# A change to a kernel

A Trainium2 kernel in raw Bass. Each change is traced through the code before it is run; then its result is given, and at the end why.

## The inputs

The reference program's inputs, by name, type and shape:

~~~text
x: float32 [64, 128, 160]
ctx_2048: float32 [64, 77, 256]
fside_S_0: float32 [128]
L0_xattn_a1_wq: float32 [160, 1280]
L0_xattn_a1_wk: float32 [160, 1280]
L0_xattn_a1_wv: float32 [160, 1280]
L0_xattn_a1_wo: float32 [1280, 160]
L0_xattn_a1_bo: float32 [160]
L0_xattn_a2_wq: float32 [160, 1280]
L0_xattn_a2_wk: float32 [256, 1280]
L0_xattn_a2_wv: float32 [256, 1280]
L0_xattn_a2_wo: float32 [1280, 160]
L0_xattn_a2_bo: float32 [160]
L0_xattn_ff_w1: float32 [160, 1280]
L0_xattn_ff_b1: float32 [1280]
L0_xattn_ff_w2: float32 [640, 160]
L0_xattn_ff_b2: float32 [160]
L0_xattn_ln1_g: float32 [160]
L0_xattn_ln1_b: float32 [160]
L0_xattn_ln2_g: float32 [160]
L0_xattn_ln2_b: float32 [160]
L0_xattn_ln3_g: float32 [160]
L0_xattn_ln3_b: float32 [160]
L1_xattn_W_q: float32 [160, 160]
L1_xattn_W_k: float32 [256, 160]
L1_xattn_W_v: float32 [256, 160]
L1_xattn_W_k_ip: float32 [256, 160]
L1_xattn_W_v_ip: float32 [256, 160]
L1_xattn_W_out: float32 [160, 160]
L1_xattn_b_out: float32 [160]
~~~

## The kernel

This version passes the check below. Parts that the changes do not touch are left out, as marked.

~~~python
import concourse.bass as bass
from concourse import mybir
from contextlib import ExitStack
def xattn_program(nc: bass.Bass, D, out: bass.AP):
    fp32 = mybir.dt.float32
    f32r = mybir.dt.float32r
    ALU = mybir.AluOpType
    ACT = mybir.ActivationFunctionType
    AX = mybir.AxisListType.X
    x_dram, ctx_dram = D["x"], D["ctx_2048"]
    B, N, C = x_dram.shape
    T, E = ctx_dram.shape[1:]
    H, DH = 20, 64
    INNER = H * DH
    FF = 4 * C
    GB = 4
    GROUPS = B // GB
    NP = H // 2
    HB = GB // 2
    HT = HB * 128
    U0 = NP * 2
    M = C - 128
    NIP = 4
    TT = T - NIP
# ... lines 25 to 29 left out
    RING = {"q": 3, "kc": 2, "vc": 2}
# ... lines 31 to 34 left out
    F = FF // 128
    STEP = 60
    L1_SLOT = [6, 7, 9, 10, 11, 13, 14, 15, 17, 18, 22, 26, 27, 29, 33, 37, 41, 45, 49, 53]
    LAST_L1_SLOT = list(range(4, 14)) + list(range(20, 30))
    L0_SLOT = [s for s in range(STEP) if s not in L1_SLOT]
    NORM_SLOT = {(0, 0): -12, (0, 1): -2, (1, 0): 25, (1, 1): 40, (2, 0): 52, (2, 1): 65, (3, 0): 60, (3, 1): 71}
# ... lines 41 to 48 stand in the diff
    CTX1_SLOT = {0: 59, 1: 65, 2: 82, 3: 89}
    LAST_CTX1_SLOT = {0: 58, 1: 65, 2: 80, 3: 85}
    ctx = ExitStack()
    with ctx:
        def sb(name, shape, dt=fp32):
            return ctx.enter_context(nc.sbuf_tensor(name, shape, dt))
# ... lines 55 to 57 left out
        q_slice = sb("q_slice", [128, RING["q"], 3, 128], f32r)
        q_split = nc.dram_tensor("q_split", [2, NP, 128, 3, 128], fp32, kind="Internal").ap()
        w_k0 = split_weights("w_k0", INNER)
        w_v0 = split_weights("w_v0", INNER)
        kc_slice = sb("kc_slice", [128, RING["kc"], 2, 2, 128], f32r)
        kc_split = nc.dram_tensor("kc_split", [NP, 128, 2, 2, 128], fp32, kind="Internal").ap()
        vc_slice = sb("vc_slice", [128, RING["vc"], 2, 2, 256], f32r)
# ... lines 65 to 76 stand in the diff
        ln_g = sb("ln_g", [128, 3, C])
        ln_b = sb("ln_b", [128, 3, C])
        bias = sb("bias", [128, 4, C])
        b_1 = sb("b_1", [128, 2 * FF // 128])
# ... lines 81 to 88 left out
        xres = sb("xres", [128, 3, HB, C])
# ... lines 90 to 101 left out
        qk = sb("qk", [128, 2, 3, HT])
        v_sb = sb("v_sb", [128, 2, HB, 4, DH])
        kx = [sb("kx0", [128, 2, 2, HB * T]), sb("kx1", [128, NP, 2, HB * T])]
        SE = sb("SE", [128, 4, 512])
# ... lines 106 to 110 left out
        later = sb("later", [128, 3, INNER])
# ... lines 112 to 118 left out
        q1st_full = sb("q1st", [128, 2 * W1 * HT], f32r)
# ... lines 120 to 139 left out
        PT = ctx.enter_context(nc.psum_tensor("PT", [128, 512], fp32))
# ... lines 141 to 185 stand in the diff
        PLAIN.append((w_2[:, :, :], D["L0_xattn_ff_w2"].rearrange("(p k) n -> k p n", k=128)))
        for w, t in (("L1_xattn_W_k_ip", w_kip), ("L1_xattn_W_v_ip", w_vip)):
            PLAIN.append((t[:, :, :], D[w].rearrange("(c k) n -> k c n", k=128)))
        PLAIN.append((w_out[:, :], D["L1_xattn_W_out"][0:128, :]))
        PLAIN.append((w_rest[96:128, :], D["L1_xattn_W_out"][128:C, :]))
        for k in range(3):
            EARLY.append((ln_g[:, k, :], D[f"L0_xattn_ln{k + 1}_g"].partition_broadcast(128)))
            EARLY.append((ln_b[:, k, :], D[f"L0_xattn_ln{k + 1}_b"].partition_broadcast(128)))
        for k, w in enumerate(("L0_xattn_a1_bo", "L0_xattn_a2_bo", "L0_xattn_ff_b2", "L1_xattn_b_out")):
            EARLY.append((bias[:, k, :], D[w].partition_broadcast(128)))
        EARLY.append((b_1[:, :], D["L0_xattn_ff_b1"].rearrange("(t p) -> p t", p=128)))
        EARLY.append((fside[:, :], D["fside_S_0"].rearrange("(p a) -> p a", a=1)))
# ... lines 198 to 241 stand in the diff
                steps = [0]
                def done(ins):
                    steps[0] += 1
                    ins.then_inc(setup_pool, 1)
                    pool.wait_ge(setup_pool, steps[0])
# ... lines 247 to 268 left out
                done(g.affine_select(out=own_head, in_=own_head, compare_op=ALU.is_ge, fill=0.0,
                                     base=NIP - 1, pattern=[[NIP, H], [0, D1]], channel_multiplier=-1))
                pk = pick[:, :, :].rearrange("p b (h n) -> p b h n", n=NIP)
                done(g.memset(pick[:, :, :], 0.0))
# ... lines 273 to 284 stand in the diff
                 "qk_done", "kc_done", "v_done",
# ... lines 286 to 289 left out
                 "qq_done", "n20_done", "d_chain", "tail_part", "sip_done", "sipe_done", "mask_done",
# ... lines 291 to 297 stand in the diff
                  ("vc", lambda name: name[0] == "v" and 2 * name[2] >= U0)]
        def l1_slots(g):
            return L1_SLOT if g < GROUPS - 1 else LAST_L1_SLOT
        UNIT_AT = {}
        for g in range(GROUPS):
# ... lines 303 to 313 left out
        FIRST, LAST = -STEP // 4, STEP * GROUPS + STEP
# ... lines 315 to 319 left out
        def slots(at):
            table = {}
            for t, what in at:
                table.setdefault(t, []).append(what)
            return lambda t: table.get(t, [])
        products_at = slots((product_slot(UNIT_AT[t]), UNIT_AT[t]) for t in sorted(UNIT_AT))
        outputs_at = slots((product_slot(UNIT_AT[t]) + OUT_LAG - PV_LAG, UNIT_AT[t]) for t in sorted(UNIT_AT))
        NORMS = sorted((STEP * g + s, g, k, h) for g in range(GROUPS) for (k, h), s in NORM_SLOT.items())
        NORM = {x[1:]: i for i, x in enumerate(NORMS)}
        REAL_NORM = {x[1:]: i for i, x in enumerate([y for y in NORMS if y[2] < 3])}
        norms_at = slots((x[0], x[1:]) for x in NORMS)
        preps_at = slots((STEP * g + PREP_SLOT[h], (g, h)) for g in range(GROUPS) for h in range(2))
# ... lines 332 to 340 stand in the diff
                           for g in range(GROUPS) for h in range(2) for w in range(W1)]
                          + [(STEP * g + K1_SLOT[1] + 1 + w, ("k1", g, 1, w)) for g in range(GROUPS) for w in range(W1)])
        late_at = slots(
            [(t, ("v", u[1], u[2] // 2)) for t, u in UNIT_AT.items() if u[0] == "l0" and u[2] % 2 == 0]
# ... lines 345 to 354 left out
        def qk_at(t):
            if l0_at(t + 2) is None:
                return []
            g, n = l0_at(t + 2)[1:]
            return [("qk", g, n)] + ([("kc", g, n - U0)] if U0 <= n < U0 + NP else [])
        JOBS = [j for t in range(FIRST, LAST) for j in qk_at(t) + late_at(t)]
        JOB = {name: n for n, name in enumerate(JOBS)}
        NTH, seen = {}, {}
        for name in JOBS:
            NTH[name] = seen[name[0]] = seen.get(name[0], 0) + 1
        SLICE = {}
        for name in JOBS:
            for kind, own in SLICED:
# ... lines 368 to 378 stand in the diff
                        "ctx1": "gv_done", "ipT": "ipT_done", "ip": "o1_done", "oT1": "o1T_done", "y": "y_done"}
            return S[freed_by[name[0]]], NTH[name]
        def bank(name):
            return PG[JOB[name] % len(PG)]
# ... lines 383 to 394 left out
        with nc.Block() as block:
# ... lines 396 to 400 left out
            def _(sp):
                def load_context(g, h):
                    if h == 0 and g >= 1:
                        sp.wait_ge(S["h_done"], NTH[("ff", g - 1, 2 * F - 1)])
                    elif h == 1:
                        sp.wait_ge(S["job_full"], JOB[("cT", g, 0)] + 1)
# ... lines 407 to 409 left out
                def store(g, b):
                    sp.wait_ge(S["y_done"], GB * g + b + 1)
                    sp.dma_start(out[GB * g + b], x1[:, b, :]).then_inc(S[f"out_done{b // HB}"], 16)
                def load_x(g, h):
                    g0, h0 = divmod(2 * g + h - 3, 2)
                    if g0 >= 0:
                        sp.wait_ge(S["down_added"], NTH[("down", g0, h0)])
                    sp.dma_start(x_of(g, h), x_dram[GB * g + HB * h:GB * g + HB * h + HB].rearrange("b n c -> n b c"))\
                        .then_inc(S[f"x_in{(2 * g + h) % 3}"], 16)
                def load_slice(kind, i):
# ... lines 420 to 452 stand in the diff
                        if kind == "q1":
                            sp.wait_ge(S["q1_done"], 2 * g + h + 1)
                            if g > 0:
                                sp.wait_ge(S["s_done"], PLACE[("l1", g - 1, W1 * (HB * h + HB) - 1)] + 1)
                            for k, src in enumerate((q1_hi, q1_lo, q1_hi)):
                                sp.dma_start(q1st[32 * k:32 * k + 32, h, w, :].bitcast(fp32), src[row:row + 32, r, :].bitcast(fp32))\
                                    .then_inc(S[f"q1_in{h}{w}"], 16)
                        else:
                            sp.wait_ge(S["k1_done"], 2 * g + 2)
                            if g > 0:
                                sp.wait_ge(S["kbd_done"], GB * W1 * g)
# ... lines 464 to 473 left out
                for h in range(2):
                    sp.wait_ge(S[f"out_done{h}"], 16 * HB * GROUPS)
            @block.tensor
            def _(pe):
# ... lines 478 to 497 left out
                def ctx_rows(ps, w, c0, n, b, rows):
                    for c in range(2):
                        for i, (hw, hc) in enumerate(SPLIT3):
                            last = mm(ps, cT[:, c, hc, TS * b:TS * b + rows], w[:, c, hw, c0:c0 + n],
                                      start=(c == 0 and i == 0), stop=(c == 1 and i == 2))
                    return last
# ... lines 504 to 510 stand in the diff
                    pe.wait_ge(S["nT_dve"], NORM[(g, k, h)] + 1)
                def job(name):
                    kind, g, i = name[0], name[1], name[-1]
                    if JOB[name] >= len(PG):
# ... lines 515 to 521 stand in the diff
                            for b in range(HB):
                                last = tr(ps[:, TS * (HB * c + b):TS * (HB * c + b + 1)],
                                          cin[:, b, 128 * c:128 * c + 128], ident[0:TS, 0:TS])
                    elif kind == "xT":
# ... lines 526 to 530 left out
                    elif kind == "qk":
# ... lines 532 to 537 stand in the diff
                            last = rows160(ps[:, HT:2 * HT], w_k0, 128 * p, h)
                    elif kind == "kc":
# ... lines 540 to 543 left out
                        last = ctx_cols(ps[:, 0:GB * TS], kc_slice[:, s, :, :, :], 0, 0, GB * TS)
                    elif kind == "v":
# ... lines 546 to 551 stand in the diff
                                last = rows160_out(o, w_v0, 128 * p, 256, h, b)
                            else:
                                last = ctx_rows(o, vc_slice[:, s, :, :, :], 0, 256, HB * h + b, T)
                    elif kind == "ff":
                        h, t = i // F, i % F
# ... lines 557 to 560 left out
                    elif kind == "down":
                        pe.wait_ge(S["h_done"], NTH[("ff", g, F * i + F - 1)])
# ... lines 563 to 604 left out
                    last.then_inc(S["job_full"], 1)
                def wo(g, n):
                    m, p = NL0 * g + n, n % NP
# ... lines 608 to 614 stand in the diff
                    for b in range(HB):
                        last = mm(PW[:, C * b:C * b + C], OTs[:, n % 2, 128 * b:128 * b + 128], w_o[n // U0][:, p, :],
                                  start=(p == 0 and b == 0), stop=(p == NP - 1), skip_group_check=True)
                    last.then_inc(S["wo_done"], 1)
                def scores(u):
# ... lines 620 to 626 left out
                    if layer == "l0":
# ... lines 628 to 630 left out
                        if n >= U0:
                            pe.wait_ge(S["kc_done"], NP * g + p + 1)
# ... lines 633 to 701 left out
            def _(act):
                a_ = nc.scalar.activation
                def take(name):
                    act.wait_ge(S["job_full"], JOB[name] + 1)
                    return bank(name)
                def job(name):
                    kind, g, i = name[0], name[1], name[-1]
                    if kind == "cT":
                        w = HB * TS
                        a_(cT[:, :, 0, w * i:w * i + w], take(name)[:, 0:2 * w].rearrange("p (c n) -> p c n", c=2),
                           ACT.Copy).then_inc(S["cT_act"], 1)
# ... lines 713 to 715 left out
                    elif kind == "qk":
                        ps = take(name)
                        last = a_(qk[:, i % 2, 0, :], ps[:, 0:HT], ACT.Copy, scale=SCALE0)
                        if i < U0:
                            for e in range(2):
                                last = a_(qk[DH * e:DH * e + DH, i % 2, 1 + e, :], ps[DH * e:DH * e + DH, HT:2 * HT],
                                          ACT.Copy)
# ... lines 723 to 728 stand in the diff
                                last = a_(kx[h][rows, i if h else i % 2, e, :].rearrange("p (b t) -> p b t", t=T),
                                          ps[rows, HB * TS * h:HB * TS * h + HB * TS].rearrange("p (b t) -> p b t", t=TS)[:, :, 0:T],
                                          ACT.Copy)
# ... lines 732 to 746 left out
                    elif kind == "k1":
# ... lines 748 to 752 left out
                        a_(k1_hi[:, r, :, TT:T], ps[:, GB * TS:GB * TS + GB * NIP].rearrange("p (b t) -> p b t", t=NIP),
                           ACT.Copy).then_inc(S["k1_hi"], 1)
# ... lines 755 to 761 left out
                    elif kind == "ipT":
                        a_(ipTs[:, :], take(name)[0:H * NIP, 0:128], ACT.Copy).then_inc(S["ipT_done"], 1)
                    elif kind == "oT1":
                        a_(o1T[:, :], take(name)[:, 0:256], ACT.Copy).then_inc(S["o1T_done"], 1)
                def ot_out(u):
# ... lines 767 to 771 left out
                    a_(OTs[:, n % 2, :], PVS[place % len(PVS)][:, 0:HT], ACT.Copy).then_inc(S["ots_done"], 1)
                def pt_out(u):
# ... lines 774 to 778 left out
                    a_(PTs[0:J, place % 3, :], PT[0:J, :], ACT.Copy).then_inc(S["pts_done"], 1)
# ... lines 780 to 794 left out
                def context_squares(g, h):
# ... lines 796 to 798 left out
                    for b in range(HB):
# ... lines 800 to 812 stand in the diff
                            ot_out(u)
                    if t in UNIT_AT:
                        exp(UNIT_AT[t])
                    for name in qk_at(t):
# ... lines 817 to 819 left out
                    for g, b, part in tails_at(t):
                        if part == 3:
                            act.wait_ge(S["sip_done"], GB * g + b + 1)
                            e = sip[:, b % 2, :, :]
                            a_(e, e, ACT.Exp).then_inc(S["sipe_done"], 1)
                    for g, h in preps_at(t):
# ... lines 826 to 833 stand in the diff
                chain = [0]
# ... lines 835 to 838 left out
                def take(name):
                    dve.wait_ge(S["job_full"], JOB[name] + 1)
# ... lines 841 to 847 stand in the diff
                    for b in range(HB):
# ... lines 849 to 886 left out
                def job(name):
# ... lines 888 to 899 left out
                    elif kind == "xT":
# ... lines 901 to 903 left out
                        v.tensor_tensor(nT[64:128, n, 1, :], ps[64:128, HT:2 * HT], nT[64:128, n, 1, :].bitcast(fp32),
                                        ALU.subtract).then_inc(S["nT_dve"], 1)
# ... lines 906 to 922 left out
                    elif kind == "k1":
# ... lines 924 to 927 left out
                        v.tensor_tensor(k1_lo[:, r, :, TT:T],
                                        ps[:, GB * TS:GB * TS + GB * NIP].rearrange("p (b t) -> p b t", t=NIP),
                                        k1_hi[:, r, :, TT:T].bitcast(fp32), ALU.subtract).then_inc(S["k1_done"], 1)
                    elif kind == "q1":
                        ps = take(name)
                        dve.wait_ge(S["q1_hi"], 2 * g + i + 1)
                        v.scalar_tensor_tensor(q1_lo[:, :, :].rearrange("p r n -> p (r n)"), ps[:, :], SCALE1,
                                               q1_hi[:, :, :].rearrange("p r n -> p (r n)").bitcast(fp32),
                                               ALU.mult, ALU.subtract).then_inc(S["q1_done"], 1)
# ... lines 937 to 955 left out
                def block_out(g, n):
                    dve.wait_ge(S["wo_done"], NL0 * g + n + 1)
                    dve.wait_ge(S["bias_added"], NORM[(g, n // U0, n // NP % 2)] + 1)
# ... lines 959 to 961 left out
                def softmax_in(u):
# ... lines 963 to 967 left out
                    if layer == "l1":
                        b, w = n // W1, n % W1
                        if w == 0 and GB * g + b >= 2:
                            dve.wait_ge(S["job_full"], JOB[("ipT",) + divmod(GB * g + b - 2, GB)] + 1)
# ... lines 972 to 982 left out
                def unit_out(u):
# ... lines 984 to 998 left out
                    gp = SE[:, place % 4, 0:4 * TT].rearrange("p (i j) -> p i j", j=TT)
                    v.tensor_tensor(gp, o[:, :, D1:D1 + TT], gp, ALU.mult).then_inc(S["on_done"], 1)
                    dve.wait_ge(S["on_done"], j)
                    v.tensor_reduce(qq[:, b % 2, 4 * w:4 * w + 4], gp, AX, ALU.add).then_inc(S["qq_done"], 1)
                def image_scores(g, b, part):
# ... lines 1004 to 1015 left out
                    else:
                        dve.wait_ge(S["tail_part"], 4 * j + 2)
                        v.tensor_reduce(r20[:, 1, :], e, AX, ALU.max).then_inc(S["tail_part"], 1)
# ... lines 1019 to 1035 stand in the diff
                        dve.wait_ge(S["sipe_done"], j + 1)
                        then(v.tensor_reduce(r20[:, 2, :], e, AX, ALU.add))
# ... lines 1038 to 1043 left out
                for t in range(FIRST, LAST):
# ... lines 1045 to 1066 left out
                    for g, b, part in tails_at(t):
                        if 0 <= part < 3:
# ... lines 1069 to 1076 stand in the diff
                own = [0]
                def then(ins):
# ... lines 1079 to 1081 left out
                def rstd_of(g, k, h):
                    pool.wait_ge(S["ln_stats"], REAL_NORM[(g, k, h)] + 1)
                    then(gp.tensor_scalar(vp[:, :].unsqueeze(2), mv[:, :, 1:2], EPS_LN, None, ALU.add))
                    gp.tensor_tensor(rstd[:, :], vp[:, :], p_mhalf[:, 0:HB], ALU.pow).then_inc(S["rstd_done"], 1)
# ... lines 1086 to 1108 left out
                def own_keys(g, k):
# ... lines 1110 to 1112 left out
                    if j > 3:
                        pool.wait_ge(S["s_done"], PLACE[("l1",) + divmod(j - 4, GB * W1)] + 1)
# ... lines 1115 to 1121 stand in the diff
                        normalise(UNIT_AT[t])
                    for g, k, h in norms_at(t - 1):
# ... lines 1124 to 1129 left out
                    for g, h in preps_at(t):
                        pool.wait_ge(S["c_sq"], HB * (2 * g + h + 1))
                        gp.tensor_tensor(cst[:, 1, :], cst[:, 0, :], p_half[0:TS, 0:HB], ALU.pow).then_inc(S["c_pow"], 1)
# ... lines 1133 to 1156 left out
~~~

## The check

Each version is built for the chip and then run in the instruction-level simulator with its race detector on. The run must end, and the outputs must be finite and agree with the reference within bounds. A version can fail by a data race, a semaphore race, a deadlock, NaN or inf, wrong values, a read of memory that it has not written, or a refusal by the build. The simulator fills memory that was never written with NaN and refuses most reads of bytes that still belong to an earlier tile.

## Change 1, to the kernel above

~~~diff
--- before.py
+++ after.py
@@ -41,8 +41,12 @@
     FF_SLOT = [56, 56, 56, 56, 56, 68, 68, 68, 68, 68]
     Q1_SLOT = [62, 73]
     PREP_SLOT = [23, 30]
-    LATER_SLOT, PLAIN_SLOT, SPLIT_LAG, COPY_LAG = 0, -2, 2, 3
-    SLICE_SLOT = {"kc": 14, "vc": 14}
+    SPLIT_SLOT = [-12, -12, -2, -1, 20, 21, 23, 24, 24, 24, 24, 25]
+    SPLIT_LOAD = [None, None, None, None, 1, 2, 3, 4, 4, 4, 4, 18]
+    RAW_LOAD = {"kc": 22, "vc": 26}
+    KEYS_ZERO = 27
+    LEAD = {"q": 2, "kc": 1, "vc": 1}
+    PLAIN_SLOT = 48
     VIP_SLOT = 58
     K1_SLOT = (52, 58)
     PT_LAG, PV_LAG, OUT_LAG = 1, 2, 3
@@ -65,12 +69,11 @@
         vc_split = nc.dram_tensor("vc_split", [NP // 2, 128, 2, 2, 256], fp32, kind="Internal").ap()
         w_o = [sb("w_o0", [128, NP, C]), sb("w_o1", [128, NP, C])]
         w_1 = split_weights("w_1", 2 * FF)
-        w_2 = sb("w_2", [128, FF // 128, C])
+        plain = sb("plain", [128, F + 4, C])
+        w_2, w_kip, w_vip = plain[:, 0:F, :], plain[:, F:F + 2, :], plain[:, F + 2:F + 4, :]
         w_q1 = split_weights("w_q1h", C)
         w_k1 = sb("w_k1h", [128, 2, 2, C], f32r)
         w_v1 = sb("w_v1h", [128, 2, 2, C], f32r)
-        w_kip = sb("w_kip", [128, 2, C])
-        w_vip = sb("w_vip", [128, 2, C])
         w_out = sb("w_out", [128, C])
         w_rest = sb("w_rest", [128, C])
         small = sb("small", [128, C])
@@ -141,45 +144,42 @@
         PVS = [ctx.enter_context(nc.psum_tensor(f"PV{i}", [128, 512], fp32)) for i in range(2)]
         def sem(name):
             return ctx.enter_context(nc.semaphore(name))
-        stage_in = [sem(f"stage_in{i}") for i in range(4)]
         wo_in = sem("wo_in")
-        low_used = sem("low_used")
-        stage_used = sem("stage_used")
         plain_in = sem("plain_in")
-        hi_done = sem("hi_done")
         setup_pool = sem("setup_pool")
+        early_in = sem("early_in")
+        x_first = sem("x_first")
+        raw_in = {k: sem(f"raw_{k}") for k in ("q", "kc", "vc")}
+        split_in = [sem(f"split_in{i}") for i in range(12)]
         copied = sem("copied")
-        early_in = sem("early_in")
-        TEMP = [q1st_full[:, 0:INNER], q1st_full[:, INNER:2 * INNER],
-                vc_slice[:, :, :, :, :].rearrange("p i c h n -> p (i c h n)")[:, 0:INNER]]
-        def copied_to(split, term, n):
-            return split.rearrange("p k n -> k p n"), term.rearrange("k (p n) -> k p n", n=n)
+        keys_zero = sem("keys_zero")
+        plain_row = plain[:, :, :].rearrange("p k n -> p (k n)")
+        keys_row = kx[1][:, :, :, :].rearrange("p a e n -> p (a e n)")
+        terms = [q1st_full[:, 0:INNER], q1st_full[:, INNER:2 * INNER],
+                 vc_slice[:, :, :, :, :].rearrange("p i c h n -> p (i c h n)")[:, 0:INNER]]
         def rest_of(w):
             return [(w[128:C, :], M * r, M * r + M) for r in range(4)]
-        def q_parts(a):
-            w, q = D[f"L0_xattn_a{a + 1}_wq"], q_split[a]
-            return [([(w[0:128, :], 0, 128)], TEMP[0], TEMP[1], INNER,
-                     [copied_to(q[:, :, 0, :], TEMP[0], 128), copied_to(q[:, :, 1, :], TEMP[1], 128)]),
-                    (rest_of(w), TEMP[2 - 2 * a], None, INNER, [copied_to(q[:, :, 2, :], TEMP[2 - 2 * a], 128)])]
-        def own_parts(name, tiles):
+        def own_parts(name, tiles, raw, rem_raw):
             w = D[name]
-            n = w.shape[1]
-            return [([(w[0:128, :], 0, 128)], tiles[0][:, :], tiles[1][:, :], n, []),
-                    (rest_of(w), tiles[2][:, :], None, n, [])]
-        def context_parts(name, split, n):
-            w = D[name]
-            return [([(w[128 * c:128 * c + 128, :], 0, 128)], TEMP[0], TEMP[1], INNER,
-                     [copied_to(split[:, :, c, 0, :], TEMP[0], n), copied_to(split[:, :, c, 1, :], TEMP[1], n)])
-                    for c in range(2)]
-        q0 = q_parts(0)
-        SPLITS = q0[0:1] + own_parts("L0_xattn_a1_wk", w_k0) + q0[1:2] + own_parts("L0_xattn_a1_wv", w_v0)
-        RESTS = [i for i, x in enumerate(SPLITS) if x[2] is None]
-        LATER = context_parts("L0_xattn_a2_wk", kc_split, 128) + q_parts(1) + context_parts("L0_xattn_a2_wv", vc_split, 256)
-        LATER += own_parts("L0_xattn_ff_w1", w_1) + own_parts("L1_xattn_W_q", w_q1)
-        for name, tile in (("L1_xattn_W_k", w_k1), ("L1_xattn_W_v", w_v1)):
-            for c in range(2):
-                LATER.append(([(D[name][128 * c:128 * c + 128, :], 0, 128)], tile[:, c, 0, :], tile[:, c, 1, :], C, []))
-        stage = [SE[:, 0:3, :].rearrange("p a b -> p (a b)")] + [later[:, i, :] for i in range(3)]
+            return [([(w[0:128, :], 0, 128)], tiles[0][:, :], tiles[1][:, :], raw, []),
+                    (rest_of(w), tiles[2][:, :], None, rem_raw, [])]
+        def context_part(name, tile, raw):
+            return ([(D[name].rearrange("(c k) n -> k c n", k=128), 0, 128)], tile[:, :, 0, :], tile[:, :, 1, :],
+                    raw.rearrange("p (c n) -> p c n", c=2), [])
+        def copied_to(j):
+            return q_split[1, :, :, j, :].rearrange("p k n -> k p n"), terms[j].rearrange("k (p n) -> k p n", n=128)
+        SPLITS = (own_parts("L0_xattn_a1_wk", w_k0, SE[:, 0:3, :].rearrange("p a b -> p (a b)")[:, 0:INNER], plain_row[:, 0:INNER])
+                  + own_parts("L0_xattn_a1_wv", w_v0, later[:, 0, :], later[:, 1, :])
+                  + own_parts("L0_xattn_ff_w1", w_1, later[:, 0, :], later[:, 1, :]))
+        q1_parts = own_parts("L0_xattn_a2_wq", terms, later[:, 2, :], keys_row[:, 0:INNER])
+        SPLITS.append(q1_parts[0][0:4] + ([copied_to(0), copied_to(1)],))
+        SPLITS += own_parts("L1_xattn_W_q", w_q1, plain_row[:, 0:C], plain_row[:, C:2 * C])
+        SPLITS.append(context_part("L1_xattn_W_k", w_k1, plain_row[:, 2 * C:4 * C]))
+        SPLITS.append(context_part("L1_xattn_W_v", w_v1, plain_row[:, 4 * C:6 * C]))
+        SPLITS.append(q1_parts[1][0:4] + ([copied_to(2)],))
+        q_raw = keys_row[:, 0:2 * INNER].rearrange("p (j n) -> p j n", j=2)
+        kc_raw = [later[:, 0, :], later[:, 1, :]]
+        vc_raw = [later[:, 2, :], plain_row[:, 0:INNER]]
         EARLY, PLAIN = [], []
         for a, w in enumerate(("L0_xattn_a1_wo", "L0_xattn_a2_wo")):
             PLAIN.append((w_o[a][:, :, :], D[w].rearrange("(p k) n -> k p n", k=128)))
@@ -198,44 +198,25 @@
         with nc.Block() as block:
             @block.sync
             def _(sp):
-                def load(i):
+                sp.dma_start(xres[:, 0, :, :], x_dram[0:HB].rearrange("b n c -> n b c")).then_inc(x_first, 16)
+                for i in range(2):
                     for src, p0, p1 in SPLITS[i][0]:
-                        sp.dma_start(stage[i % 4][p0:p1, 0:INNER], src).then_inc(stage_in[i % 4], 16)
-                for i in range(4):
-                    load(i)
-                for dst, src in EARLY:
-                    sp.dma_start(dst, src, allow_slow_non_contiguous=True).then_inc(early_in, 16)
-                for i in range(len(SPLITS)):
-                    sp.wait_ge(stage_used, i + 1)
-                    if i in RESTS:
-                        sp.wait_ge(low_used, RESTS.index(i) + 1)
-                    if i + 4 < len(SPLITS):
-                        load(i + 4)
-                    for dst, src in SPLITS[i][4]:
-                        sp.dma_start(dst, src.bitcast(fp32)).then_inc(copied, 16)
-                sp.wait_ge(early_in, 16 * len(EARLY))
-                sp.wait_ge(copied, 16 * sum(len(x[4]) for x in SPLITS))
+                        sp.dma_start(SPLITS[i][3][p0:p1], src).then_inc(split_in[i], 16)
+                w = D["L0_xattn_a1_wq"]
+                sp.dma_start(q_raw[:, 0, :], w[0:128, :]).then_inc(raw_in["q"], 16)
+                for src, p0, p1 in rest_of(w):
+                    sp.dma_start(q_raw[p0:p1, 1, :], src).then_inc(raw_in["q"], 16)
+                for i in range(2, 4):
+                    for src, p0, p1 in SPLITS[i][0]:
+                        sp.dma_start(SPLITS[i][3][p0:p1], src).then_inc(split_in[i], 16)
             @block.scalar
             def _(act):
-                count = [0, 0, 0, 0]
-                for i, (parts, hi, lo, n, _) in enumerate(SPLITS):
-                    count[i % 4] += 16 * len(parts)
-                    act.wait_ge(stage_in[i % 4], count[i % 4])
-                    nc.scalar.activation(hi, stage[i % 4][:, 0:n], mybir.ActivationFunctionType.Copy)\
-                        .then_inc(hi_done, 1)
+                for dst, src in EARLY:
+                    act.dma_start(dst, src, allow_slow_non_contiguous=True).then_inc(early_in, 16)
             @block.vector
             def _(dve):
                 nc.vector.memset(gv[:, :, :, :], 1.0)
                 nc.vector.memset(qk[:, :, :, :], 0.0)
-                for i, (parts, hi, lo, n, _) in enumerate(SPLITS):
-                    s = stage[i % 4]
-                    dve.wait_ge(hi_done, i + 1)
-                    if lo is not None:
-                        nc.vector.tensor_tensor(lo, s[:, 0:n], hi.bitcast(fp32), ALU.subtract).then_inc(stage_used, 1)
-                    else:
-                        nc.vector.tensor_tensor(hi[M:2 * M], s[M:2 * M, 0:n], hi[M:2 * M].bitcast(fp32), ALU.subtract)\
-                            .then_inc(stage_used, 1)
-                dve.wait_ge(stage_used, len(SPLITS))
             @block.gpsimd
             def _(pool):
                 g = nc.gpsimd
@@ -273,12 +254,6 @@
                 done(g.affine_select(out=pk, in_=pk, compare_op=ALU.not_equal, fill=1.0, base=0,
                                      pattern=[[-NIP, GB], [0, H], [-1, NIP]], channel_multiplier=1))
                 done(g.memset(kx[0][:, :, :, :], 0.0))
-                done(g.memset(kx[1][:, :, :, :], 0.0))
-                for i in RESTS:
-                    hi, s, rows = SPLITS[i][1], stage[i % 4], slice(3 * M, 4 * M)
-                    pool.wait_ge(hi_done, i + 1)
-                    g.tensor_tensor(hi[rows], s[rows, 0:INNER], hi[rows].bitcast(fp32), ALU.subtract).then_inc(low_used, 1)
-                    pool.wait_ge(low_used, RESTS.index(i) + 1)
         names = ["x_in0", "x_in1", "x_in2", "c_in", "out_done0", "out_done1", "job_full",
                  "ln_stats", "ln_t", "rstd_done", "nx_done", "nT_act", "nT_dve", "bias_added",
                  "c_sq", "c_pow", "c_dve", "cT_act", "cT_dve",
@@ -291,7 +266,9 @@
                  "ipT_done", "o1_done", "o1T_done", "y_done", "pool_own"]
         names += [f"q1_in{h}{w}" for h in range(2) for w in range(W1)] + [f"k1_in{w}" for w in range(W1)]
         names += [f"{kind}_in{i}" for kind in RING for i in range(RING[kind])]
-        names += ["later_in0", "later_in1", "later_in2", "later_hi", "later_used", "later_copied"]
+        names += [f"{kind}_{what}" for kind in RING for what in ("high", "made")]
+        names += [f"{kind}_stored{i}" for kind in RING for i in range(RING[kind])]
+        names += ["split_high", "split_done"]
         S = {n: sem(n) for n in names}
         SLICED = [("q", lambda name: name[0] == "qk"),
                   ("kc", lambda name: name[0] == "kc"),
@@ -332,9 +309,10 @@
         tails_at = slots((tail_slot(g, b) + d, (g, b, d)) for g in range(GROUPS) for b in range(GB) for d in range(-1, 9))
         contexts_at = slots((max(FIRST, STEP * g + (PREP_SLOT[0] + 2 if h else FF_SLOT[-1] + 1 - STEP)), (g, h))
                             for g in range(GROUPS) for h in range(2))
-        later_at = slots((LATER_SLOT + 2 * i, i) for i in range(len(LATER)))
+        splits_at = slots((s, i) for i, s in enumerate(SPLIT_SLOT))
+        split_loads_at = slots((s, i) for i, s in enumerate(SPLIT_LOAD) if s is not None)
         xs_at = slots((max(FIRST, STEP * (g - 1) + (FF_SLOT[0] + 2 if h else FF_SLOT[F] + 2 - STEP)), (g, h))
-                      for g in range(GROUPS) for h in range(2))
+                      for g in range(GROUPS) for h in range(2) if g + h)
         def ctx1_slot(g, b):
             return STEP * g + (CTX1_SLOT if g < GROUPS - 1 else LAST_CTX1_SLOT)[b]
         stacks_at = slots([(STEP * g + Q1_SLOT[h] + 1 + w, ("q1", g, h, w))
@@ -368,11 +346,33 @@
                 if own(name):
                     SLICE[name] = (kind, sum(1 for x in SLICE.values() if x[0] == kind))
         NAME_OF = {x: name for name, x in SLICE.items()}
-        AFTER_COPIES = [("qk", 0, U0), ("kc", 0, 0), ("v", 0, U0 // 2)]
+        JOB_SLOT = {name: t for t in range(FIRST, LAST) for name in qk_at(t) + late_at(t)}
+        def what_of(kind, name):
+            return (name[2] // U0, name[2] % NP) if kind == "q" else name[2] % (NP if kind == "kc" else NP // 2)
+        FIRST_USE = {}
+        for name in JOBS:
+            if name in SLICE and not (name[0] == "qk" and name[2] >= U0):
+                kind = SLICE[name][0]
+                FIRST_USE.setdefault((kind, what_of(kind, name)), SLICE[name])
+        MADE = set(FIRST_USE.values())
         AFTER_SPLITS = next(name for name in JOBS if name[0] in ("ff", "q1", "k1", "ctx1"))
-        JOB_SLOT = {name: t for t in range(FIRST, LAST) for name in qk_at(t) + late_at(t)}
-        slices_at = slots((JOB_SLOT[NAME_OF[(kind, i - RING[kind])]] + 1 if i >= RING[kind] else
-                           SLICE_SLOT.get(kind, FIRST), (kind, i)) for kind, i in NAME_OF)
+        makes_at = slots((JOB_SLOT[NAME_OF[x]] - LEAD[x[0]], x) for x in sorted(MADE))
+        stores_at = slots((JOB_SLOT[NAME_OF[x]] - LEAD[x[0]] + 1, x) for x in sorted(MADE))
+        slices_at = slots((JOB_SLOT[NAME_OF[(kind, i - RING[kind])]] + 1, (kind, i))
+                          for kind, i in NAME_OF if (kind, i) not in MADE)
+        def made_up_to(kind, i):
+            return sum(1 for k, j in MADE if k == kind and j <= i)
+        def made_in_slot(kind, r, i):
+            return sum(1 for k, j in MADE if k == kind and j <= i and j % RING[kind] == r)
+        def slice_tile(kind, i):
+            r = i % RING[kind]
+            if kind == "q":
+                return q_slice[:, r, :, :]
+            return kc_slice[:, r, :, :, :] if kind == "kc" else vc_slice[:, r, :, :, :]
+        def slice_dram(kind, name):
+            if kind == "q":
+                return q_split[name[2] // U0, name[2] % NP]
+            return kc_split[name[2]] if kind == "kc" else vc_split[name[2] % (NP // 2)]
         def read_out(name):
             freed_by = {"xT": "nT_dve", "qk": "qk_done", "kc": "kc_done", "v": "v_done", "cT": "cT_dve", "ff": "h_done",
                         "down": "down_added", "q1": "q1_done", "k1": "k1_done", "vip": "vip_done",
@@ -420,33 +420,54 @@
                     n = RING[kind]
                     if i >= n:
                         sp.wait_ge(S["job_full"], JOB[NAME_OF[(kind, i - n)]] + 1)
+                    if NAME_OF[(kind, i)] == ("qk", 0, U0):
+                        sp.wait_ge(copied, 16 * 3)
                     name = NAME_OF[(kind, i)]
-                    if name in AFTER_COPIES:
-                        sp.wait_ge(S["later_copied"], 16 * sum(len(x[4]) for x in LATER))
-                    if kind == "q":
-                        src, dst = q_split[name[2] // U0, name[2] % NP], q_slice[:, i % RING[kind], :, :]
-                    if kind == "kc":
-                        src, dst = kc_split[name[2]], kc_slice[:, i % RING[kind], :, :, :]
-                    if kind == "vc":
-                        src, dst = vc_split[name[2] % (NP // 2)], vc_slice[:, i % RING[kind], :, :, :]
-                    sp.dma_start(dst.bitcast(fp32), src).then_inc(S[f"{kind}_in{i % n}"], 16)
+                    first = FIRST_USE.get((kind, what_of(kind, name)))
+                    if first is not None and i < 2 * made_up_to(kind, i):
+                        if made_in_slot(kind, i % n, i):
+                            sp.wait_ge(S[f"{kind}_stored{i % n}"], 16 * made_in_slot(kind, i % n, i))
+                        r = first[1] % n
+                        sp.wait_ge(S[f"{kind}_stored{r}"], 16 * made_in_slot(kind, r, first[1]))
+                    sp.dma_start(slice_tile(kind, i).bitcast(fp32), slice_dram(kind, NAME_OF[(kind, i)]))\
+                        .then_inc(S[f"{kind}_in{i % n}"], 16)
+                def store_slice(kind, i):
+                    sp.wait_ge(S[f"{kind}_made"], made_up_to(kind, i))
+                    sp.dma_start(slice_dram(kind, NAME_OF[(kind, i)]), slice_tile(kind, i).bitcast(fp32))\
+                        .then_inc(S[f"{kind}_stored{i % RING[kind]}"], 16)
+                def load_split(i):
+                    if i < len(SPLITS) - 1:
+                        sp.wait_ge(S["split_done"], 4)
+                    else:
+                        sp.wait_ge(S["q_made"], NP)
+                    for src, p0, p1 in SPLITS[i][0]:
+                        sp.dma_start(SPLITS[i][3][p0:p1], src).then_inc(split_in[i], 16)
+                def load_raw(kind):
+                    sp.wait_ge(S["split_done"], 6 if kind == "kc" else len(SPLITS) - 1)
+                    w = D["L0_xattn_a2_wk" if kind == "kc" else "L0_xattn_a2_wv"]
+                    for c, raw in enumerate(kc_raw if kind == "kc" else vc_raw):
+                        sp.dma_start(raw, w[128 * c:128 * c + 128, :]).then_inc(raw_in[kind], 16)
                 for t in range(FIRST, LAST):
-                    for i in later_at(t - COPY_LAG):
-                        if LATER[i][4]:
-                            sp.wait_ge(S["later_used"], i + 1)
-                        for dst, src in LATER[i][4]:
-                            sp.dma_start(dst, src.bitcast(fp32)).then_inc(S["later_copied"], 16)
-                    for i in later_at(t):
-                        if i >= 3:
-                            sp.wait_ge(S["later_used"], i - 2)
-                        for src, p0, p1 in LATER[i][0]:
-                            sp.dma_start(later[p0:p1, i % 3, 0:LATER[i][3]], src).then_inc(S[f"later_in{i % 3}"], 16)
+                    for kind, i in stores_at(t):
+                        store_slice(kind, i)
+                    for i in splits_at(t - 1):
+                        if SPLITS[i][4]:
+                            sp.wait_ge(S["split_done"], i + 1)
+                        for dst, src in SPLITS[i][4]:
+                            sp.dma_start(dst, src.bitcast(fp32)).then_inc(copied, 16)
                     for kind, i in slices_at(t):
                         load_slice(kind, i)
+                    if t in (FIRST, 6):
+                        w, src = PLAIN[0 if t == FIRST else 1]
+                        sp.dma_start(w, src, allow_slow_non_contiguous=True).then_inc(wo_in, 16)
+                    for i in split_loads_at(t):
+                        load_split(i)
+                    for kind, slot in RAW_LOAD.items():
+                        if t == slot:
+                            load_raw(kind)
                     if t == PLAIN_SLOT:
-                        sp.dma_start(PLAIN[0][0], PLAIN[0][1], allow_slow_non_contiguous=True).then_inc(wo_in, 16)
-                    if t == LATER_SLOT + 1:
-                        for dst, src in PLAIN[1:]:
+                        sp.wait_ge(S["vc_made"], NP // 2)
+                        for dst, src in PLAIN[2:]:
                             sp.dma_start(dst, src, allow_slow_non_contiguous=True).then_inc(plain_in, 16)
                     for kind, g, h, w in stacks_at(t):
                         r, row = (0, 32 * w) if w < 4 else (1, 96)
@@ -504,7 +525,10 @@
                 def slice_in(name):
                     kind, i = SLICE[name]
                     n = RING[kind]
-                    pe.wait_ge(S[f"{kind}_in{i % n}"], 16 * (i // n + 1))
+                    if (kind, i) in MADE:
+                        pe.wait_ge(S[f"{kind}_made"], made_up_to(kind, i))
+                    else:
+                        pe.wait_ge(S[f"{kind}_in{i % n}"], 16 * (i // n + 1 - made_in_slot(kind, i % n, i)))
                     return i % n
                 def wait_nT(g, k, h):
                     pe.wait_ge(S["nT_act"], NORM[(g, k, h)] + 1)
@@ -515,7 +539,8 @@
                         pe.wait_ge(*read_out(JOBS[JOB[name] - len(PG)]))
                     ps = bank(name)
                     if name == AFTER_SPLITS:
-                        pe.wait_ge(S["later_used"], len(LATER))
+                        pe.wait_ge(S["split_done"], len(SPLITS))
+                        pe.wait_ge(plain_in, 16 * (len(PLAIN) - 2))
                     if kind == "cT":
                         pe.wait_ge(S["c_dve"], HB * (2 * g + i + 1))
                         for c in range(2):
@@ -532,6 +557,8 @@
                         a, h, p = i // U0, i // NP % 2, i % NP
                         if p == 0:
                             wait_nT(g, a, h)
+                        if (g, i) == (0, 0):
+                            pe.wait_ge(S["split_done"], 2)
                         s = slice_in(name)
                         last = rows160(ps[:, 0:HT], [q_slice[:, s, j, :] for j in range(3)], 0, h)
                         if a == 0:
@@ -546,6 +573,8 @@
                         a, h, p = 2 * i // U0, 2 * i // NP % 2, 2 * i % NP
                         if a == 1:
                             s = slice_in(name)
+                        elif (g, i) == (0, 0):
+                            pe.wait_ge(S["split_done"], 4)
                         for b in range(HB):
                             o = ps[0:K0[a], 256 * b:256 * b + 256]
                             if a == 0:
@@ -608,7 +637,7 @@
                     if m == 0:
                         pe.wait_ge(wo_in, 16)
                     if m == U0:
-                        pe.wait_ge(plain_in, 16 * (len(PLAIN) - 1))
+                        pe.wait_ge(wo_in, 32)
                     pe.wait_ge(S["ots_done"], m + 1)
                     if p == 0 and m > 0:
                         pe.wait_ge(S["x_done"], block_of(g, n))
@@ -723,6 +752,8 @@
                         last.then_inc(S["qk_done"], 1)
                     elif kind == "kc":
                         ps = take(name)
+                        if (g, i) == (0, 0):
+                            act.wait_ge(keys_zero, 1)
                         for h in range(2):
                             for e in range(2):
                                 rows = slice(DH * e, DH * e + DH)
@@ -800,13 +831,28 @@
                         if g + h + b:
                             act.wait_ge(S["c_sq"], HB * (2 * g + h) + b)
                         a_(csq, cin[:, b, :], ACT.Square, accum_out=cst[:, 0, b:b + 1]).then_inc(S["c_sq"], 1)
-                def later_high(i):
-                    parts, hi, lo, n, copies = LATER[i]
-                    act.wait_ge(S[f"later_in{i % 3}"], 16 * sum(len(x[0]) for x in LATER[i % 3:i + 1:3]))
-                    before = sum(len(x[4]) for x in LATER[0:i])
-                    if copies and before:
-                        act.wait_ge(S["later_copied"], 16 * before)
-                    a_(hi, later[:, i % 3, 0:n], ACT.Copy).then_inc(S["later_hi"], 1)
+                def split_high(i):
+                    parts, hi, lo, raw, _ = SPLITS[i]
+                    act.wait_ge(split_in[i], 16 * len(parts))
+                    a_(hi, raw, ACT.Copy).then_inc(S["split_high"], 1)
+                def slice_high(kind, i):
+                    n, name, tile = RING[kind], NAME_OF[(kind, i)], slice_tile(kind, i)
+                    act.wait_ge(raw_in[kind], 16 * (5 if kind == "q" else 2))
+                    if kind == "vc" and i == 0:
+                        act.wait_ge(copied, 16 * 3)
+                    if i >= n:
+                        act.wait_ge(S["job_full"], JOB[NAME_OF[(kind, i - n)]] + 1)
+                        if made_in_slot(kind, i % n, i - 1):
+                            act.wait_ge(S[f"{kind}_stored{i % n}"], 16 * made_in_slot(kind, i % n, i - 1))
+                    if kind == "q":
+                        p = name[2] % NP
+                        a_(tile[:, 0:3:2, :], q_raw[:, :, 128 * p:128 * p + 128], ACT.Copy).then_inc(S["q_high"], 1)
+                    else:
+                        c0, w = (128 * name[2], 128) if kind == "kc" else (256 * (name[2] % (NP // 2)), 256)
+                        for c, whole in enumerate(kc_raw if kind == "kc" else vc_raw):
+                            last = a_(tile[:, c, 0, :], whole[:, c0:c0 + w], ACT.Copy)
+                        last.then_inc(S[f"{kind}_high"], 1)
+                act.wait_ge(early_in, 16 * len(EARLY))
                 for t in range(FIRST, LAST):
                     for u in outputs_at(t):
                         if u[0] == "l0":
@@ -826,8 +872,10 @@
                         context_squares(g, h)
                     for name in late_at(t):
                         job(name)
-                    for i in later_at(t - SPLIT_LAG):
-                        later_high(i)
+                    for i in splits_at(t):
+                        split_high(i)
+                    for kind, i in makes_at(t):
+                        slice_high(kind, i)
             @block.vector
             def _(dve):
                 v = nc.vector
@@ -841,7 +889,12 @@
                     return bank(name)
                 def norm_stats(g, k, h):
                     if k == 0:
-                        dve.wait_ge(S[f"x_in{(2 * g + h) % 3}"], 16 * ((2 * g + h) // 3 + 1))
+                        if g + h == 0:
+                            dve.wait_ge(x_first, 16)
+                            dve.wait_ge(early_in, 16 * len(EARLY))
+                        else:
+                            m = 2 * g + h
+                            dve.wait_ge(S[f"x_in{m % 3}"], 16 * (m // 3 + (1 if m % 3 else 0)))
                     else:
                         dve.wait_ge(S["x_done"], 4 * g + 2 * (k - 1) + h + 1)
                     x, i = x_of(g, h), REAL_NORM[(g, k, h)] + 1
@@ -1019,17 +1072,33 @@
                         dve.wait_ge(S["tail_part"], 4 * j + 3)
                         v.tensor_tensor(e, e, r20[:, 1, :].unsqueeze(2).to_broadcast([128, H, NIP]), ALU.subtract)\
                             .then_inc(S["sip_done"], 1)
-                def later_low(i):
-                    parts, hi, lo, n, copies = LATER[i]
-                    s = later[:, i % 3, 0:n]
-                    dve.wait_ge(S["later_hi"], i + 1)
+                def split_low(i):
+                    parts, hi, lo, raw, _ = SPLITS[i]
+                    dve.wait_ge(S["split_high"], i + 1)
                     if lo is not None:
-                        v.tensor_tensor(lo, s, hi.bitcast(fp32), ALU.subtract).then_inc(S["later_used"], 1)
+                        v.tensor_tensor(lo, raw, hi.bitcast(fp32), ALU.subtract).then_inc(S["split_done"], 1)
                     else:
                         for r in (1, 3):
                             rows = slice(M * r, M * r + M)
-                            last = v.tensor_tensor(hi[rows], s[rows], hi[rows].bitcast(fp32), ALU.subtract)
-                        last.then_inc(S["later_used"], 1)
+                            last = v.tensor_tensor(hi[rows], raw[rows], hi[rows].bitcast(fp32), ALU.subtract)
+                        last.then_inc(S["split_done"], 1)
+                def slice_low(kind, i):
+                    name, tile = NAME_OF[(kind, i)], slice_tile(kind, i)
+                    dve.wait_ge(S[f"{kind}_high"], made_up_to(kind, i))
+                    if kind == "q":
+                        p = name[2] % NP
+                        cols = slice(128 * p, 128 * p + 128)
+                        v.tensor_tensor(tile[:, 1, :], q_raw[:, 0, cols], tile[:, 0, :].bitcast(fp32), ALU.subtract)
+                        for r in (1, 3):
+                            rows = slice(M * r, M * r + M)
+                            last = v.tensor_tensor(tile[rows, 2, :], q_raw[rows, 1, cols], tile[rows, 2, :].bitcast(fp32),
+                                                   ALU.subtract)
+                    else:
+                        c0, w = (128 * name[2], 128) if kind == "kc" else (256 * (name[2] % (NP // 2)), 256)
+                        for c, whole in enumerate(kc_raw if kind == "kc" else vc_raw):
+                            last = v.tensor_tensor(tile[:, c, 1, :], whole[:, c0:c0 + w], tile[:, c, 0, :].bitcast(fp32),
+                                                   ALU.subtract)
+                    last.then_inc(S[f"{kind}_made"], 1)
                 def image_probs(g, b, part):
                     e, j = sip[:, b % 2, :, :], GB * g + b
                     if part == 3:
@@ -1069,8 +1138,10 @@
                             image_scores(g, b, part)
                         elif 3 <= part < 5:
                             image_probs(g, b, part)
-                    for i in later_at(t - SPLIT_LAG):
-                        later_low(i)
+                    for i in splits_at(t):
+                        split_low(i)
+                    for kind, i in makes_at(t):
+                        slice_low(kind, i)
             @block.gpsimd
             def _(pool):
                 gp = nc.gpsimd
@@ -1115,7 +1186,11 @@
                     gp.tensor_tensor(kbd[:, j % 3, :, :], k1st[:, w, b, :].unsqueeze(1).to_broadcast([96, 4, T]),
                                      head_of_row[0:96, :].unsqueeze(2).to_broadcast([96, 4, T]), ALU.mult)\
                         .then_inc(S["kbd_done"], 1)
+                pool.wait_ge(early_in, 16 * len(EARLY))
                 for t in range(FIRST, LAST):
+                    if t == KEYS_ZERO:
+                        pool.wait_ge(S["split_done"], len(SPLITS))
+                        gp.memset(kx[1][:, :, :, :], 0.0).then_inc(keys_zero, 1)
                     if t + 2 in UNIT_AT and l0_at(t + 2) is None:
                         own_keys(*UNIT_AT[t + 2][1:])
                     if l0_at(t) is not None:
~~~

### Trace

1. The diff, hunk by hunk.
 - Slot tables: `SPLIT_SLOT`, `SPLIT_LOAD`, `RAW_LOAD`, `KEYS_ZERO`, `LEAD`, `PLAIN_SLOT = 48`.
 - SBUF: `plain` replaces `w_2`, `w_kip`, `w_vip`, which become views of it.
 - Semaphores and `SPLITS`: raw data staged in `SE`, `later`, `plain_row`, `keys_row`.
 - First block: SP and ACT only issue loads; the splits and the `kx[1]` memset are gone.
 - Names: `*_high`, `*_made`, `*_stored{i}`, `split_high`, `split_done`.
 - Tables for makes, stores and slices.
 - SP: `store_slice`, `load_split`, `load_raw`, and two weight loads on `wo_in`.
 - PE: waits in `slice_in`, `job`, `wo`.
 - ACT, DVE: split and make work; `early_in` and `x_first` waits.
 - Pool: `keys_zero`.

2. Space. `plain` is F + 4 blocks of C, the sum of the three tiles it replaces, so SBUF does not grow. With rest rows packed four times M on 128 partitions, C = 160, M = 32, F = 5; `plain_row` has 1440 columns and a 1280-column raw part fits.

3. Are the staging buffers free when reloaded? Splits 0..3 use `SE`, `plain_row`, `later` 0 and 1. `load_split` for 4..10 does `sp.wait_ge(S["split_done"], 4)`, so `later` 0, 1 and `plain_row` are read out. Split 11 reuses `keys_row[:, 0:INNER]`, the q raw, after `q_made >= 10`; the tenth q make is at slot 15 and the load at 18. kc raw (`later` 0, 1) waits `split_done >= 6`; vc raw (`later` 2, `plain_row`) waits 11. The final plain loads wait `vc_made >= 5`. Every reuse has its wait.

4. Is `SE` overwritten by unit 0 while split 0 reads it? The first qk job on PE has `pe.wait_ge(S["split_done"], 2)`, and unit 0's exponentials need its scores. That closes it.

5. q ring, 3 slots. `L0_SLOT` begins 0,1,2,3,4,5,8,12,16,19, so jobs n = 0..9 stand at -2,-1,0,1,2,3,6,10,14,17; makes two slots before, stores one after the make. Make 3 (slot -1) waits job 0 and `q_stored0 >= 16`; store 0 stands at -3. Make 9 (slot 15) waits job 6 (slot 6) and three stores. Slice 10 loads at 11 into ring 1 after `q_stored1 >= 48` (i = 1, 4, 7; store 7 at 9) and `q_stored0 >= 16`. `slice_in` asks 16*(10//3 + 1 - 3) = 16, the first load on `q_in1`. Slice 12 asks 16*(5 - 4) = 16. The counts agree and no cycle appears.

6. kc and vc. n = 20 is slot 35; kc job 0 at 33, make at 32, store at 33; make 2 (slot 35) waits job 0 and its store. v job 10 at 35, make at 34; the makes end at 45. Load vc 5 at 44 follows store 3 at 43; load 6 at 47 follows store 4 at 46. Group 1 reloads of kc (i = 10..19 < 20) wait on the stores. No order is inverted on SP.

7. Can `terms[2]`, laid over `vc_slice`, be lost? ACT waits `copied >= 48` before vc make 0 (slot 34), and SP waits the same before slice ("qk", 0, 20) at slot 30. Copies are issued at 24 and 26. All three `copied` increments are met by one full count. The later write of `q1st` comes from SP after that wait.

8. `kx[1]`: Pool waits `split_done >= 12`, then zeroes it and raises `keys_zero`; ACT waits `keys_zero` at kc (0, 0), slot 33. Every reader of `keys_row` has finished by then.

9. x and early loads. (0, 0) uses `x_first`; m = 3 asks `x_in0 >= 16`, its first load. `early_in` is awaited at its full count on ACT, DVE and Pool. Each `split_in[i]` is separate and awaited in full; `raw_in` likewise (5 or 2 DMAs). `plain_in` is awaited at `len(PLAIN) - 2`, matching `PLAIN[2:]`.

10. `wo_in`. SP issues `PLAIN[0]` at FIRST = -15 and `PLAIN[1]` at slot 6, both `.then_inc(wo_in, 16)`. PE does `pe.wait_ge(wo_in, 16)` at m == 0 and `pe.wait_ge(wo_in, 32)` at m == 20. The old code put `PLAIN[1]` on `plain_in`, so `wo_in` had one DMA. Question: can the second DMA's increments help meet the wait for 16? The Trainium skill's DMA page says up to 16 engines each post +1 independently, and that two DMAs in flight sharing one semaphore let a partial wait pass early; queue order does not order completions. So the second issue must follow PE's wait, or the first completion.

11. Which SP waits up to slot 6 could give that? SP itself never waits on `wo_in`. `store_slice` of q 6 at slot 5 waits `q_made >= 7`, reached by DVE at slot 4 after ACT's make 6, which waits job n = 3 (PE slot 1) and `q_stored0`. `load_split` waits only `split_done >= 4`. `wo(0, 0)` needs `ots_done >= 1`, from ACT at about slot 3 (`OUT_LAG` = 3), so PE reaches the `wo_in` wait no earlier. The printed ACT and DVE work at slot 4 concerns the outputs of units 0 and 1 and unit 4's exponential; `block_out`, which waits on `wo_done`, belongs to the end of a block. No printed chain puts PE's wait before SP's slot 6. PE's loop order is left out, and a `wo` placed before the scores of unit 4 could supply such a chain.

12. Weighing. Staging, ring counts, zeroing and copies close on their waits. What stays open is the shared `wo_in`: a wait for 16 that increments of two DMAs can meet, with no printed order between that wait and the second issue. The likeliest first failure is a semaphore race there; if an unseen order on PE closes it, the version should pass.

Verdict before the run: it fails with a semaphore race (chance of passing: 42 in 100).

### Result

The version passed the check.

## Why change 1 passed

A near version deadlocked:

~~~text
DeadlockException: Deadlock detected!
simulate(): machine quiescent with 37 timeline(s) still parked — deadlock:
  core 0 I-194: parked on SemWait { wait: SyncWait { sync_type: semaphore, id: 210, ant_name: Some("q_stored0"), wait_mode: sem_ge_imm, wait_value: Some(64), wait_reg: None }, receive_overhead_ns: 0 }
  core 0 I-37951: parked on SemWait { wait: SyncWait { sync_type: semaphore, id: 128, ant_name: Some("job_full"), wait_mode: sem_ge_imm, wait_value: Some(18), wait_reg: None }, receive_overhead_ns: 8 }
[cut]
~~~

From that version to this one:

~~~diff
--- before.py
+++ after.py
@@ -348,10 +348,11 @@
         NAME_OF = {x: name for name, x in SLICE.items()}
         JOB_SLOT = {name: t for t in range(FIRST, LAST) for name in qk_at(t) + late_at(t)}
+        def what_of(kind, name):
+            return (name[2] // U0, name[2] % NP) if kind == "q" else name[2] % (NP if kind == "kc" else NP // 2)
         FIRST_USE = {}
         for name in JOBS:
             if name in SLICE and not (name[0] == "qk" and name[2] >= U0):
                 kind = SLICE[name][0]
-                what = {"q": (name[2] // U0, name[2] % NP), "kc": name[2], "vc": name[2] % (NP // 2)}[kind]
-                FIRST_USE.setdefault((kind, what), SLICE[name])
+                FIRST_USE.setdefault((kind, what_of(kind, name)), SLICE[name])
         MADE = set(FIRST_USE.values())
         AFTER_SPLITS = next(name for name in JOBS if name[0] in ("ff", "q1", "k1", "ctx1"))
@@ -422,7 +423,11 @@
                     if NAME_OF[(kind, i)] == ("qk", 0, U0):
                         sp.wait_ge(copied, 16 * 3)
-                    if (kind, i - 1) in MADE:
-                        for r in range(n):
-                            sp.wait_ge(S[f"{kind}_stored{r}"], 16 * made_in_slot(kind, r, i))
+                    name = NAME_OF[(kind, i)]
+                    first = FIRST_USE.get((kind, what_of(kind, name)))
+                    if first is not None and i < 2 * made_up_to(kind, i):
+                        if made_in_slot(kind, i % n, i):
+                            sp.wait_ge(S[f"{kind}_stored{i % n}"], 16 * made_in_slot(kind, i % n, i))
+                        r = first[1] % n
+                        sp.wait_ge(S[f"{kind}_stored{r}"], 16 * made_in_slot(kind, r, first[1]))
                     sp.dma_start(slice_tile(kind, i).bitcast(fp32), slice_dram(kind, NAME_OF[(kind, i)]))\
                         .then_inc(S[f"{kind}_in{i % n}"], 16)
~~~

The place most easily broken is reloading a `q` slice from DRAM soon after the stores that fill it. SP issues both stores and loads in program order, so a load that waits for a store further down SP's own stream never ends. That rule follows from the code.

With jobs n = 0..9 at slots -2,-1,0,1,2,3,6,10,14,17, make 9 stands at 15 and its store at 16, while slice 10 loads at 11. The near version tests `(kind, i - 1) in MADE`, true for slice 10, and waits on all three rings with `made_in_slot(kind, r, i)`. Ring 0 counts slices 0, 3, 6, 9, so it asks 64, but SP has issued only three of those stores, 48. The message shows exactly `q_stored0`, `wait_value: Some(64)`. I-194 is likely SP at that load; the other parked wait is likely a consequence.

The passing version asks for what slice 10 needs: `q_stored1 >= 48` for its ring slot (stores of 1, 4, 7, the last at 9) and, through `r = first[1] % n`, `q_stored0 >= 16` for its source. Slice 12 asks `q_stored0 >= 64`, but loads at 18, after store 9. For `vc`, slice 5 at 44 needs store 3 at 43, not store 4 at 46.

The trace in hindsight. Step 10 asked a sound question; steps 11 and 12 went wrong. Step 11 inferred from `ots_done` that PE reaches the `wo_in` wait no earlier than about slot 3, but in `wo` the line `pe.wait_ge(wo_in, 16)` stands before the wait on `ots_done`, so that bound does not follow. Step 12 forecast a race because "no printed order between that wait and the second issue" was found, and so read an unproved order as a missing one. The run reports no race on `wo_in`. The printed code gives half a chain: SP's store of q 6 at slot 5 waits `q_made >= 7`, and ACT's make 6 runs at slot 4 after `exp(UNIT_AT[4])`, hence after PE's scores of unit 4. Step 11 stated this, and that a `wo` before those scores would complete it; it should have ranked the race as possible and left the pass ahead. Which order protected the wait is not shown. The Trainium skill's DMA page does warn of two DMAs in flight on one semaphore, and the pass settles nothing about that on a chip (not run).

Step 5 counted slices 10 and 12 correctly and step 6 the `vc` loads, so the near version's fault place was closed soundly.

To carry over. When one queue both stores tiles and later reloads them, check for each reload that every store its wait counts is issued earlier in that queue's own order, and count no more stores than the ring slot and the source need.
